# A change to a kernel

A Trainium2 kernel in raw Bass. Each change is traced through the code before it is run; then its result is given, and at the end why.

## The inputs

The reference program's inputs, by name, type and shape:

~~~text
x: float32 [8, 1024, 128]
adj: int32 [1024, 1024]
L0_gnn_mlp1_w: float32 [128, 256]
L0_gnn_mlp1_b: float32 [256]
L0_gnn_mlp2_w: float32 [256, 128]
L0_gnn_mlp2_b: float32 [128]
L0_gnn_W_fc: float32 [256, 256]
L0_gnn_a_fc: float32 [512, 1]
L0_gnn_W_hand: float32 [128, 128]
L0_gnn_a_hand: float32 [256, 1]
L1_gnn_wq: float32 [128, 128]
L1_gnn_bq: float32 [128]
L1_gnn_wk: float32 [128, 128]
L1_gnn_bk: float32 [128]
L1_gnn_wv: float32 [128, 128]
L1_gnn_bv: float32 [128]
L1_gnn_wo: float32 [128, 128]
L1_gnn_bo: float32 [128]
~~~

## The kernel

This version passes the check below. Parts that the changes do not touch are left out, as marked.

~~~python
from contextlib import ExitStack
import concourse.bass as bass
from concourse import mybir
ALU = mybir.AluOpType
ACT = mybir.ActivationFunctionType
AX = mybir.AxisListType
F32 = mybir.dt.float32
F16 = mybir.dt.float16
BF16 = mybir.dt.bfloat16
I32 = mybir.dt.int32
P = 128
BANK = 512
ALPHA = 0.2
# ... lines 14 to 16 left out
M_TOP = 60000.0
TINY = 1.0e-30
EPS = 1.0e-5
class Signal:
    def __init__(self, ctx, nc, name, per, first=0):
        self.sem, self.per, self.first = ctx.enter_context(nc.semaphore(name)), per, first
    def at(self, b, n):
        return b * self.per + (n + self.first)
class Fills:
# ... lines 26 to 33 left out
    def index(self, name, k=0):
        return self.first[name] + k
    def emptied(self, n):
        return self.nth[n] + 1
    def count(self, reader):
        return self.reader.count(reader)
def build(nc, x, adj, w1, b1, w2, b2, wfc, wfcT, afc, wh, whT, ah, wqT, bq, wkT, bk, wvT, bv, woT, bo, eye, out):
    B, N, D = x.shape
    NT = N // P
    NC = N // BANK
    TC = BANK // P
    F = w1.shape[1]
    FK = F // P
    H = 4
    HD = D // H
    GW = F + 1
    HW = D + 1
    SCALE = float(HD) ** -0.5
# ... lines 52 to 66 stand in the diff
        def ps(name, shape, dt=F32):
            return ctx.enter_context(nc.psum_tensor(name, shape, dt))
        def signal(name, per=1, first=0):
            return Signal(ctx, nc, name, per, first)
# ... lines 71 to 84 stand in the diff
        b1s = sb("b1s", [P, FK])
        b2s = sb("b2s", [P, 1])
        wqs, wks, wvs, wos = (sb(n, [P, D]) for n in ("wqs", "wks", "wvs", "wos"))
        bqs, bks = sb("bqs", [P, 1]), sb("bks", [P, 1])
# ... lines 89 to 95 stand in the diff
        minus1 = sb("minus1", [P, 1])
        xin = sb("xin", [P, NT, D])
        xT = sb("xT", [P, N])
# ... lines 99 to 108 left out
        uv = sb("uv", [P, 2, NT])
# ... lines 110 to 140 stand in the diff
        s_neg = signal("s_neg")
# ... lines 142 to 144 left out
        s_mtc = signal("s_mtc")
# ... lines 146 to 151 stand in the diff
        s_f2top = signal("s_f2top", 2)
        s_diag = signal("s_diag", 2)
        s_topn = signal("s_topn", 4)
        s_uv = signal("s_uv", 4)
# ... lines 156 to 163 stand in the diff
        s_bc = signal("s_bc", 2)
# ... lines 165 to 196 stand in the diff
            sp.sem_inc(s_out.sem, 1)
            sp.dma_start(pw[:, :, :].bitcast(I32), adj.rearrange("(t p) j -> p t j", p=P)).then_inc(s_adj.sem, 16)
            for dst, src in (
# ... lines 200 to 208 left out
                (bqs[:, :], bq.rearrange("(p o) -> p o", o=1)), (bks[:, :], bk.rearrange("(p o) -> p o", o=1)),
# ... lines 210 to 236 stand in the diff
                stack(b)
                store(b)
            sp.wait_ge(s_out.sem, 16 * B + 1)
        @block.gpsimd
        def _(pool):
            for n, (dst, value) in enumerate(((ones[:, :], 1.0), (hx[:, :, GW:GW + 1], 1.0), (h2x[:, :, HW:HW + 1], 1.0),
                                              (kst[KS:KS + 1, :, :], -1.0), (half[:, :], -0.5))):
# ... lines 244 to 255 stand in the diff
                power(b + 1, stat, s_ln, s_pow)
                power(b, stat2, s_ln2, s_pow2)
            power(B - 1, stat2, s_ln2, s_pow2)
        @block.scalar
        def _(act):
            act.sem_inc(x_act.sem, 1)
            act.sem_inc(f_act.sem, 1)
            for jt in range(NT):
                act.wait_ge(s_mtr.sem, jt + 1)
# ... lines 265 to 275 stand in the diff
                    act.wait_ge(s_p1.sem, s_p1.at(b, NT))
                nc.scalar.activation(uv[:, 0, :], hxt[:, :, 0], ACT.Exp, bias=top[:, 1:2]).then_inc(s_uv.sem, 1)
                nc.scalar.activation(uv[:, 1, :], hxt[:, :, 0], ACT.Exp, bias=top[:, 2:3],
                                     scale=ALPHA).then_inc(s_uv.sem, 1)
            def factors(b, n):
                for c in range(NC):
                    k = XF.emptied(XF.index(("f1", "f12")[n], c))
                    act.wait_ge(x_dve.sem, x_dve.at(b, k))
                    nc.scalar.activation(rrep[:, c * BANK:(c + 1) * BANK], rrep[:, c * BANK:(c + 1) * BANK],
                                         ACT.Exp, scale=1.0 - ALPHA).then_inc(s_r.sem, 1)
# ... lines 286 to 294 stand in the diff
                for hp in range(2):
                    n = 2 * s + hp
                    act.wait_ge(s_full.sem, s_full.at(b, SF.index("st", n) + 1))
                    nc.scalar.activation(pt[:, jt % 2, 2 * hp:2 * hp + 2, :].rearrange("p h c -> p (h c)"),
                                         pss[SF.index("st", n) % 2][:, :], ACT.Exp, scale=SCALE).then_inc(f_act.sem, 1)
            def body(b1, b0):
                if b0 is not None:
# ... lines 302 to 312 left out
                    for jt in range(NT):
                        x_filled(b0, "h", jt)
                        nc.scalar.activation(hx[:, jt, 0:GW], px[XF.index("h", jt) % 2][:, 0:GW],
                                             ACT.Copy).then_inc(x_act.sem, 1)
                if b1 is not None:
                    act.wait_ge(s_full.sem, s_full.at(b1, SF.index("x1T") + 1))
                    nc.scalar.activation(x1T[:, :], pss[SF.index("x1T") % 2][:, :], ACT.Copy).then_inc(f_act.sem, 1)
                if b0 is not None:
# ... lines 321 to 337 stand in the diff
                    if b0 is not None and s == R2_AT:
                        for c in range(NC):
                            x_filled(b0, "r2", c)
                            nc.scalar.activation(r2T[:, c * BANK:(c + 1) * BANK], px[XF.index("r2", c) % 2][:, :],
                                                 ACT.Relu, bias=b2s[:, :],
                                                 accum_out=r2sum[:, c:c + 1]).then_inc(x_act.sem, 1)
                    if b0 is not None and s == H2_AT:
                        for n in range(NT // 2):
                            x_filled(b0, "h2", n)
                            nc.scalar.activation(
                                h2x[:, 2 * n:2 * n + 2, 0:HW],
                                px[XF.index("h2", n) % 2][:, 0:2 * HW].rearrange("p (t f) -> p t f", t=2),
                                ACT.Copy).then_inc(x_act.sem, 1)
# ... lines 351 to 353 left out
                if b1 is not None:
# ... lines 355 to 365 stand in the diff
            body(B - 1, None)
        @block.vector
        def _(dve):
            dve.sem_inc(x_dve.sem, 1)
            dve.sem_inc(f_dve.sem, 1)
# ... lines 371 to 397 left out
            def find_top(b, n, hxt):
                done = XF.emptied(XF.index(("h", "h2")[n], (NT, NT // 2)[n] - 1))
# ... lines 400 to 403 left out
                src = x_filled(b, ("top1", "top2")[n])
                nc.vector.reduce_max(top[:, 0:1], src[:, 0:P], axis=AX.X).then_inc(x_dve.sem, 1)
                dve.wait_ge(x_dve.sem, x_dve.at(b, XF.emptied(XF.index(("top1", "top2")[n]))))
                nc.vector.tensor_scalar(top[:, 1:2], top[:, 0:1], -1.0, None, ALU.mult).then_inc(s_topn.sem, 1)
                nc.vector.tensor_scalar(top[:, 2:3], top[:, 0:1], -ALPHA, None, ALU.mult).then_inc(s_topn.sem, 1)
                for c in range(NC):
# ... lines 410 to 438 stand in the diff
                for jt in range(NT):
                    nc.vector.tensor_scalar(pw[:, jt, :], rrep[:, :], uv[:, 0, jt:jt + 1], uv[:, 1, jt:jt + 1],
                                            ALU.mult, ALU.max).then_inc(s_p1.sem, 1)
            def halves(g):
                return slice(g * NT // 2, (g + 1) * NT // 2)
# ... lines 444 to 463 stand in the diff
                    src = x_filled(b, "zT", n)
                    r = r1T[:, k, c * BANK:(c + 1) * BANK]
                    nc.vector.scalar_tensor_tensor(r, src[:, :], -1.0, r, ALU.add, ALU.add).then_inc(x_dve.sem, 1)
            def gat1_weights(b):
# ... lines 468 to 472 left out
                src = x_filled(b, "hm")
# ... lines 474 to 476 left out
                for jt in range(NT):
                    nc.vector.tensor_scalar(pw[:, jt, :], rrep[:, :], uv[:, 0, jt:jt + 1], uv[:, 1, jt:jt + 1],
                                            ALU.mult, ALU.max).then_inc(s_p2.sem, 1)
                    dve.wait_ge(s_p2.sem, s_p2.at(b, 2 * jt + 1))
                    nc.vector.scalar_tensor_tensor(pw[:, jt, :], maskT[:, jt, :], 0.0, pw[:, jt, :],
# ... lines 482 to 488 stand in the diff
                nc.vector.tensor_scalar(rden[:, tt], src[:, :, D], TINY, None, ALU.max).then_inc(s_den2.sem, 1)
                dve.wait_ge(s_den2.sem, s_den2.at(b, 2 * n + 1))
                nc.vector.reciprocal(rden[:, tt], rden[:, tt]).then_inc(s_den2.sem, 1)
                dve.wait_ge(s_den2.sem, s_den2.at(b, 2 * n + 2))
                nc.vector.tensor_tensor(x2[:, tt, :], src[:, :, 0:D], rden[:, tt].unsqueeze(2).to_broadcast([P, 2, D]),
                                        ALU.mult).then_inc(x_dve.sem, 1)
                dve.wait_ge(x_dve.sem, x_dve.at(b, XF.emptied(XF.index("att2", n))))
                for it in range(2 * n, 2 * n + 2):
                    nc.vector.scalar_tensor_tensor(x2[:, it, :], hmean[:, :], dead[:, it:it + 1], x2[:, it, :],
                                                   ALU.mult, ALU.add).then_inc(s_x2.sem, 1)
            def gat1_min(b):
                dve.wait_ge(s_x2.sem, s_x2.at(b, NT))
                nc.vector.tensor_scalar(e2, x2, 0.0, None, ALU.min).then_inc(s_min.sem, 1)
            def residual1(b):
# ... lines 503 to 508 stand in the diff
                    nc.vector.scalar_tensor_tensor(x2[:, tt, :], src, -1.0, x2[:, tt, :], ALU.add,
                                                   ALU.add).then_inc(x_dve.sem, 1)
                    dve.wait_ge(x_dve.sem, x_dve.at(b, XF.emptied(XF.index("r2n", c))))
                    nc.vector.scalar_tensor_tensor(x2[:, tt, :], x2[:, tt, :], 0.0, xin[:, tt, :], ALU.max,
                                                   ALU.add).then_inc(s_y.sem, 1)
# ... lines 514 to 521 stand in the diff
                                        bvs[:, :].unsqueeze(1).to_broadcast([P, NT, D]),
# ... lines 523 to 562 stand in the diff
                if b0 is not None:
# ... lines 564 to 574 left out
                for n in range(H * NT):
                    if b1 is not None:
                        row_max(b1, n)
                    if b0 is not None:
                        for it in range(att1_through(n - 1) // NT, att1_through(n) // NT):
                            gat0_row(b0, it)
                        if n == H * NT * 3 // 4:
# ... lines 582 to 610 stand in the diff
            body(None, 0)
# ... lines 612 to 615 left out
        def _(pe):
# ... lines 617 to 635 left out
            pe.wait_ge(s_dead.sem, NT + 2 + FK)
            def x_room(b, name, k=0):
                n = XF.index(name, k)
                if n < 2:
                    pe.wait_ge(x_act.sem, x_act.at(b, 0))
                elif XF.reader[n - 2] == "act":
                    pe.wait_ge(x_act.sem, x_act.at(b, XF.emptied(n - 2)))
                else:
                    pe.wait_ge(x_dve.sem, x_dve.at(b, XF.emptied(n - 2)))
                return px[n % 2]
# ... lines 646 to 661 left out
            def f1_rows(b, n, w, src):
                for c in range(NC):
                    dst = x_room(b, ("f1", "f12")[n], c)
                    for k in range(len(w)):
                        last = nc.tensor.matmul(dst[:, :], w[k], src[k][:, c * BANK:(c + 1) * BANK],
# ... lines 667 to 677 stand in the diff
                        dst = x_room(b, "r1", k * NC + c)
                        emptied_act(b, "xT", c)
                        nc.tensor.matmul(dst[:, :], w1s[:, k * P:(k + 1) * P], xT[:, c * BANK:(c + 1) * BANK],
# ... lines 681 to 688 left out
            def att1(b, first, end):
                for m in range(first, end):
                    it, jt = m // NT, m % NT
                    if jt == 0:
                        x_room(b, "att1", it)
                    if it == 0:
                        pe.wait_ge(s_p1.sem, s_p1.at(b, jt + 1))
                    last = nc.tensor.matmul(px[XF.index("att1", it) % 2][:, 0:GW], pw[:, jt, it * P:(it + 1) * P],
                                            hx[:, jt, 1:GW + 1], start=(jt == 0), stop=(jt == NT - 1))
                    if jt == NT - 1:
                        last.then_inc(x_full.sem, 1)
            def turn_z(b, first, end):
                for n in range(first, end):
                    k, c = n % FK, n // FK
                    dst = x_room(b, "zT", n)
                    pe.wait_ge(s_z.sem, s_z.at(b, c + 1))
                    for t in range(TC):
                        last = nc.tensor.transpose(dst[:, t * P:(t + 1) * P],
                                                   att[:, c * TC + t, k * P:(k + 1) * P], ident[:, :])
                    last.then_inc(x_full.sem, 1)
# ... lines 709 to 711 left out
                    pe.wait_ge(x_dve.sem, x_dve.at(b, XF.emptied(XF.index("zT", FK * (c + 1) - 1))))
# ... lines 713 to 729 left out
            def att2(b, it):
                if it % 2 == 0:
                    x_room(b, "att2", it // 2)
                dst = px[XF.index("att2", it // 2) % 2]
                t = it % 2
                for jt in range(NT):
                    if it == 0:
                        pe.wait_ge(s_p2.sem, s_p2.at(b, 2 * jt + 2))
                    last = nc.tensor.matmul(dst[:, t * HW:(t + 1) * HW], pw[:, jt, it * P:(it + 1) * P],
                                            h2x[:, jt, 1:HW + 1], start=(jt == 0), stop=(jt == NT - 1))
                if t == 1:
                    last.then_inc(x_full.sem, 1)
            def turn_r2(b):
                for c in range(NC):
                    dst = x_room(b, "r2n", c)
                    for t in range(TC):
                        n = c * TC + t
                        last = nc.tensor.transpose(dst[:, t * P:(t + 1) * P], r2T[:, n * P:(n + 1) * P], ident[:, :])
# ... lines 748 to 754 stand in the diff
            def queries_or_keys(b, n, w):
                dst = s_room(b, "q", n)
                pe.wait_ge(f_act.sem, f_act.at(b, SF.emptied(SF.index("x1T"))))
# ... lines 758 to 766 left out
                last.then_inc(s_full.sem, 1)
# ... lines 768 to 773 stand in the diff
                last.then_inc(s_full.sem, 1)
            def turn_max(b):
                pe.wait_ge(f_dve.sem, f_dve.at(b, SF.emptied(SF.index("max", H * NT - 1))))
                nc.tensor.transpose(po[0:H * NT, 0:P], mx[:, :], ident[:, :]).then_inc(s_mxT.sem, 1)
            def scores(b, s):
                c, jt = s // NT, s % NT
                for hp in range(2):
                    dst = s_room(b, "st", 2 * s + hp)
                    for g in range(2):
# ... lines 783 to 785 left out
                        last = nc.tensor.matmul(dst[:, g * BANK:(g + 1) * BANK], identb[:, :],
                                                maskT[:, jt, c * BANK:(c + 1) * BANK], start=False, stop=True)
                    last.then_inc(s_full.sem, 1)
# ... lines 789 to 811 stand in the diff
            def projection(b):
                dst = s_room(b, "onT")
                pe.wait_ge(f_dve.sem, f_dve.at(b, SF.emptied(SF.index("on"))))
# ... lines 815 to 823 left out
            def body(b1, b0):
# ... lines 825 to 832 left out
                if b0 is not None:
                    f1_rows(b0, 0, [wa1[:, k, :] for k in range(FK)], [r1T[:, k, :] for k in range(FK)])
                if b1 is not None:
                    queries_or_keys(b1, 1, wks)
# ... lines 837 to 845 stand in the diff
                    if b0 is not None:
# ... lines 847 to 852 stand in the diff
                        scores(b1, s)
                        if s:
# ... lines 855 to 863 stand in the diff
                            second_h(b0)
                        if s == F2_AT:
# ... lines 866 to 868 left out
                        if s >= ATT2_AT:
                            att2(b0, s - ATT2_AT)
# ... lines 871 to 876 stand in the diff
                    projection(b1)
# ... lines 878 to 881 left out
def kernel(x, adj, L0_gnn_mlp1_w, L0_gnn_mlp1_b, L0_gnn_mlp2_w, L0_gnn_mlp2_b, L0_gnn_W_fc, L0_gnn_a_fc,
# ... lines 883 to 887 left out
    def rows(a):
# ... lines 889 to 912 left out
~~~

## The check

Each version is built for the chip and then run in the instruction-level simulator with its race detector on. The run must end, and the outputs must be finite and agree with the reference within bounds. A version can fail by a data race, a semaphore race, a deadlock, NaN or inf, wrong values, a read of memory that it has not written, or a refusal by the build. The simulator fills memory that was never written with NaN and refuses most reads of bytes that still belong to an earlier tile. The race detector takes semaphore waits and drains, with what follows from them, as order. Queue order serves between TensorE's matmuls and transposes, except in the row-tile case below; on another engine it does not order a compute instruction's write after an earlier compute instruction's read, whatever the distance. It also counts as data races, when nothing orders them, two engines on one PSUM bank and 32-partition quadrant, reads included; two matmuls from different row tiles of one tiling mode into one bank and quadrant; and two Pool instructions in which different Q7 cores both read or both write the same 16 partitions, the cores being counted from each operand's start partition. A wait on an engine's compute instruction covers its earlier compute instructions. Most reads of SBUF or PSUM bytes last written under another tensor's name are refused, padding included.

## Change 1, to the kernel above

~~~diff
--- before.py
+++ after.py
@@ -52,15 +52,18 @@
     KS = 3 * HD
     assert D == P and FK == 2 and NC == 2
     XF = Fills([("xT", NC, "act"), ("r1", FK * NC, "act"), ("h", NT, "act"), ("top1", 1, "dve"),
-                ("f1", NC, "dve"), ("att1", NT, "dve"), ("zT", FK * NC, "dve"), ("r2", NC, "act"),
+                ("f1", NC, "dve"), ("att1", NT, "act"), ("zT", FK * NC, "dve"), ("r2", NC, "act"),
                 ("h2", NT // 2, "act"), ("top2", 1, "dve"), ("f12", NC, "dve"), ("hm", 1, "dve"),
                 ("att2", NT // 2, "dve"), ("r2n", NC, "dve")])
     SF = Fills([("x1T", 1, "act"), ("q", 1, "dve"), ("k", 1, "dve"), ("v", 1, "dve"), ("max", H * NT, "dve"),
                 ("st", NC * NT * 2, "act"), ("on", 1, "dve"), ("onT", 1, "act"), ("proj", 1, "dve")])
-    Z_AT, R2_AT, H2_AT, F2_AT, ATT2_AT = 1, 3, 4, 5, 8
-    AHEAD = 2
+    Z_AT, R2_AT, H2_AT, F2_AT, ATT2_AT = 1, 2, 3, 4, 9
+    AHEAD, BEHIND = 1, 1
     def att1_through(n):
-        return AHEAD * NT + (n + 1) * (NT - AHEAD) * NT // (H * NT)
+        return AHEAD * NT + (n + 1) * (NT - AHEAD - BEHIND) * NT // (H * NT)
+    LN_VAR = NT + 7
+    LN_ALL = LN_VAR + 4 + NT
+    NS = 3
     with ExitStack() as ctx:
         def sb(name, shape, dt=F32):
             return ctx.enter_context(nc.sbuf_tensor(name, shape, dt))
@@ -71,14 +74,11 @@
         ident = sb("ident", [P, P])
         identb = sb("identb", [P, P], BF16)
         ones = sb("ones", [P, P])
-        headsel = sb("headsel", [P, H])
         w1s = sb("w1s", [P, F])
         w2s = sb("w2s", [P, FK, D])
         wfx = sb("wfx", [P, FK, GW])
-        wfTs = sb("wfTs", [P, FK, F])
         wa1 = sb("wa1", [P, FK, P])
         whx = sb("whx", [P, HW])
-        whTs = sb("whTs", [P, D])
         wh1 = sb("wh1", [P, P])
         afs = sb("afs", [P, FK, 2])
         ahs = sb("ahs", [P, 2])
@@ -89,7 +89,6 @@
         bvs, bos = sb("bvs", [P, D]), sb("bos", [P, D])
         mask = sb("mask", [P, NT, N], BF16)
         maskT = sb("maskT", [P, NT, N], BF16)
-        neg = sb("neg", [P, N], BF16)
         rowtop = sb("rowtop", [P, NT])
         dead = sb("dead", [P, NT])
         half = sb("half", [P, NT])
@@ -110,31 +109,39 @@
         rrep = sb("rrep", [P, N])
         pw = sb("pw", [P, NT, N])
         rden = sb("rden", [P, NT])
+        nrden = sb("nrden", [P, NT])
         att = sb("att", [P, NT, F])
         el = sb("el", [P, NT, F])
-        stat = sb("stat", [P, 8, NT])
+        xh = el[:, NT // 2:NT, :].rearrange("p t f -> p (t f)").rearrange("p (t f) -> p t f", t=NT)
+        bn = sb("bn", [P, NT, 6])
+        stat = sb("stat", [P, 10, NT])
         x1 = sb("x1", [P, NT, D])
         x1T = sb("x1T", [P, N])
-        qkhi = sb("qkhi", [P, 2, N], F16)
-        qklo = sb("qklo", [P, 2, N], F16)
+        qp = sb("qp", [P, 2, N], F16)
+        kp = sb("kp", [P, 2, N], F16)
         qst = sb("qst", [KS + 1, H, N], F16)
         kst = sb("kst", [KS + 1, H, N], F16)
         vs = sb("vs", [P, NT, D])
-        junk = sb("junk", [P, N], BF16)
+        sm = sb("sm", [P, NS, N])
         mx = sb("mx", [P, H * NT])
+        mx16 = sb("mx16", [P, H * NT], F16)
+        nb = sb("nb", [P, H * NT])
+        den = sb("den", [P, H * NT])
         mrow = sb("mrow", [H * NT, P], F16)
         pt = sb("pt", [P, 2, H, BANK])
         oT = sb("oT", [P, N])
-        dT = sb("dT", [P, N])
-        sq2 = dT[:, :].rearrange("p (t d) -> p t d", d=D)
-        dn = sb("dn", [P, NT, H])
+        rdn = sb("rdn", [P, H * NT])
         on = sb("on", [P, NT, D])
-        y2 = sb("y2", [P, NT, D])
-        stat2 = sb("stat2", [P, 8, NT])
+        bn2 = sb("bn2", [P, NT, 6])
+        stat2 = sb("stat2", [P, 10, NT])
+        setup = pt[:, :, :, :].rearrange("p a h c -> p (a h c)")
+        wfTs = setup[:, 0:FK * F].rearrange("p (k f) -> p k f", k=FK)
+        whTs = setup[:, FK * F:FK * F + D]
+        neg = setup[:, FK * F + D:FK * F + D + N // 2].bitcast(BF16)
         px = [ps(f"px{n}", [P, BANK]) for n in range(2)]
         pss = [ps(f"pss{n}", [P, N]) for n in range(2)]
         po = ps("po", [P, BANK])
-        pd = ps("pd", [P, BANK])
+        po1 = ps("po1", [P, BANK])
         s_w = signal("s_w")
         s_adj = signal("s_adj")
         s_const = signal("s_const")
@@ -146,6 +153,7 @@
         s_wa = signal("s_wa")
         s_wac = signal("s_wac")
         s_xin = signal("s_xin", 16)
+        s_xh = signal("s_xh", 16)
         x_full = signal("x_full", XF.total)
         x_act = signal("x_act", XF.count("act"), 1)
         x_dve = signal("x_dve", XF.count("dve"), 1)
@@ -156,8 +164,8 @@
         s_r = signal("s_r", 2 * NC)
         s_p1 = signal("s_p1", NT)
         s_p2 = signal("s_p2", 2 * NT)
-        s_rden = signal("s_rden", NT)
-        s_min = signal("s_min", 3)
+        s_rden = signal("s_rden", 2 * NT)
+        s_min = signal("s_min", 1)
         s_e1 = signal("s_e1", 3)
         s_e2 = signal("s_e2", 3)
         s_z = signal("s_z", 3)
@@ -165,32 +173,31 @@
         s_den2 = signal("s_den2", 2 * (NT // 2))
         s_x2 = signal("s_x2", NT)
         s_y = signal("s_y", NC, 1)
-        s_ln = signal("s_ln", 10)
-        s_sq = signal("s_sq", 1)
+        s_ln = signal("s_ln", LN_ALL)
         s_pow = signal("s_pow", 1)
         s_full = signal("s_full", SF.total)
         f_act = signal("f_act", SF.count("act"), 1)
         f_dve = signal("f_dve", SF.count("dve"), 1)
         s_hi = signal("s_hi", 2)
-        s_stq = signal("s_stq", 16 * 3 * H)
-        s_stk = signal("s_stk", 16 * 3 * H)
+        s_stack = [signal(f"s_stack{h}", 16 * 4) for h in range(H)]
         s_go = signal("s_go", H * NT)
+        s_m16 = signal("s_m16", H * NT // 2)
+        s_nb = signal("s_nb", H * NT // 2)
+        s_den = signal("s_den", H * NT)
         s_mxT = signal("s_mxT", 1)
         s_mrow = signal("s_mrow", 1)
         s_mdma = signal("s_mdma", 16)
         s_pv = signal("s_pv", NC * NT, 1)
-        s_oT = signal("s_oT", 2 * NC)
-        s_dn = signal("s_dn", 1)
+        s_oT = signal("s_oT", NC)
         s_dnr = signal("s_dnr", 2)
         s_y2 = signal("s_y2", 1)
-        s_ln2 = signal("s_ln2", 10)
-        s_sq2 = signal("s_sq2", 1)
+        s_ln2 = signal("s_ln2", LN_ALL)
         s_pow2 = signal("s_pow2", 1)
         s_out = signal("s_out", 16, 1)
         x_nat = x.rearrange("b (t p) d -> b p t d", p=P)
         o_nat = out.rearrange("b (t p) d -> b p t d", p=P)
         N_W = 18
-        CONSTS = 7
+        CONSTS = 6
         block = ctx.enter_context(nc.Block())
         @block.sync
         def _(sp):
@@ -210,27 +217,34 @@
                 (bvs[:, :], bv), (bos[:, :], bo),
             ):
                 sp.dma_start(dst, src).then_inc(s_w.sem, 16)
+            def load_head(b):
+                sp.wait_ge(s_z.sem, s_z.at(b - 1, 2))
+                sp.dma_start(xh, x_nat[b]).then_inc(s_xh.sem, 16)
             def load_x(b):
                 sp.wait_ge(s_y.sem, s_y.at(b, 0))
                 sp.dma_start(xin[:, :, :], x_nat[b]).then_inc(s_xin.sem, 16)
             def stack(b):
-                for n, (st, parts, sig) in enumerate(((qst, (qkhi, qklo, qkhi), s_stq),
-                                                      (kst, (qkhi, qkhi, qklo), s_stk))):
-                    sp.wait_ge(f_dve.sem, f_dve.at(b, SF.emptied(SF.index("q", n))))
-                    for g, part in enumerate(parts):
-                        for h in range(H):
-                            sp.dma_start(st[g * HD:(g + 1) * HD, h, :],
-                                         part[h * HD:(h + 1) * HD, n, :]).then_inc(sig.sem, 16)
+                sp.wait_ge(f_dve.sem, f_dve.at(b, SF.emptied(SF.index("k"))))
+                for h in range(H):
+                    rows = slice(h * HD, (h + 1) * HD)
+                    for dst, src in ((qst[0:2 * HD, h, :], qp[rows, :, :]),
+                                     (kst[0:2 * HD, h, :], kp[rows, 0:1, :].to_broadcast([HD, 2, N])),
+                                     (qst[2 * HD:3 * HD, h, :], qp[rows, 0, :]),
+                                     (kst[2 * HD:3 * HD, h, :], kp[rows, 1, :])):
+                        sp.dma_start(dst, src).then_inc(s_stack[h].sem, 16)
                 sp.wait_ge(s_mrow.sem, s_mrow.at(b, 1))
                 sp.dma_start(qst[KS:KS + 1, :, :].rearrange("o h (t c) -> o (h t) c", c=P),
                              mrow[:, :]).then_inc(s_mdma.sem, 16)
             def store(b):
-                sp.wait_ge(s_ln2.sem, s_ln2.at(b, 10))
-                sp.dma_start(o_nat[b], y2[:, :, :]).then_inc(s_out.sem, 16)
+                sp.wait_ge(s_ln2.sem, s_ln2.at(b, LN_ALL))
+                sp.dma_start(o_nat[b], on[:, :, :]).then_inc(s_out.sem, 16)
+            sp.dma_start(xh, x_nat[0]).then_inc(s_xh.sem, 16)
             load_x(0)
+            load_head(1)
             load_x(1)
             with sp.Fori(0, B - 2) as b:
                 stack(b)
+                load_head(b + 2)
                 load_x(b + 2)
                 store(b)
             for b in (B - 2, B - 1):
@@ -244,12 +258,10 @@
                 nc.gpsimd.memset(dst, value).then_inc(s_const.sem, 1)
                 pool.wait_ge(s_const.sem, n + 1)
             pool.wait_ge(s_w.sem, 16 * (N_W + 1))
-            nc.gpsimd.tensor_copy(headsel[:, :], ident[:, 0:P:HD]).then_inc(s_const.sem, 1)
-            pool.wait_ge(s_const.sem, CONSTS - 1)
             nc.gpsimd.tensor_copy(identb[:, :], ident[:, :]).then_inc(s_const.sem, 1)
             pool.wait_ge(s_const.sem, CONSTS)
             def power(b, st, ln, done):
-                pool.wait_ge(ln.sem, ln.at(b, 5))
+                pool.wait_ge(ln.sem, ln.at(b, LN_VAR))
                 nc.gpsimd.tensor_tensor(st[:, 3, :], st[:, 2, :], half[:, :], ALU.pow).then_inc(done.sem, 1)
             power(0, stat, s_ln, s_pow)
             with pool.Fori(0, B - 1) as b:
@@ -265,11 +277,24 @@
                 nc.scalar.activation(maskT[:, jt, :], px[jt % 2][:, :].bitcast(BF16), ACT.Copy).then_inc(s_mtc.sem, 1)
             def x_filled(b, name, k=0):
                 act.wait_ge(x_full.sem, x_full.at(b, XF.index(name, k) + 1))
-            def elus(b, n, part):
-                act.wait_ge(s_min.sem, s_min.at(b, n + 1))
-                nc.scalar.activation(part, part, ACT.Exp).then_inc(s_e1.sem, 1)
+            def elus(b, n, part, sign):
+                nc.scalar.activation(part, part, ACT.Exp, scale=sign).then_inc(s_e1.sem, 1)
                 act.wait_ge(s_e1.sem, s_e1.at(b, n + 1))
                 nc.scalar.activation(part, part, ACT.Exp, bias=minus1[:, :]).then_inc(s_e2.sem, 1)
+            def gat0_row(b, it):
+                src = px[XF.index("att1", it) % 2]
+                act.wait_ge(s_rden.sem, s_rden.at(b, 2 * it + 2))
+                nc.scalar.activation(att[:, it, :], src[:, 0:F], ACT.Relu, scale=rden[:, it:it + 1])
+                nc.scalar.activation(el[:, it, :], src[:, 0:F], ACT.Relu,
+                                     scale=nrden[:, it:it + 1]).then_inc(x_act.sem, 1)
+                if it % (NT // 2) == NT // 2 - 1:
+                    g = it // (NT // 2)
+                    act.wait_ge(x_act.sem, x_act.at(b, XF.emptied(XF.index("att1", it))))
+                    elus(b, g, el[:, g * NT // 2:(g + 1) * NT // 2, :], -1.0)
+            def row_sum(b, n):
+                act.wait_ge(s_nb.sem, s_nb.at(b, n // 2 + 1))
+                nc.scalar.activation(sm[:, n % NS, :], sm[:, n % NS, :], ACT.Exp, bias=nb[:, n:n + 1], scale=SCALE,
+                                     accum_out=den[:, n:n + 1]).then_inc(s_den.sem, 1)
             def powers(b, n, hxt):
                 act.wait_ge(s_topn.sem, s_topn.at(b, 2 * n + 2))
                 if n == 1:
@@ -286,9 +311,6 @@
             act.wait_ge(s_w.sem, 16 * (N_W + 1))
             act.wait_ge(s_const.sem, CONSTS)
             act.wait_ge(s_wac.sem, 4)
-            def square(b, ln, done, dst, src):
-                act.wait_ge(ln.sem, ln.at(b, 3))
-                nc.scalar.activation(dst, src, ACT.Square).then_inc(done.sem, 1)
             def exps(b, s):
                 jt = s % NT
                 act.wait_ge(s_pv.sem, s_pv.at(b, max(s - 1, 0)))
@@ -321,17 +343,27 @@
                     powers(b0, 0, hx)
                 if b1 is not None:
                     act.wait_ge(s_full.sem, s_full.at(b1, SF.index("q") + 1))
-                    nc.scalar.activation(qkhi[:, 0, :], pss[SF.index("q") % 2][:, :], ACT.Identity,
+                    nc.scalar.activation(qp[:, 0, :], pss[SF.index("q") % 2][:, :], ACT.Identity,
                                          bias=bqs[:, :]).then_inc(s_hi.sem, 1)
                 if b0 is not None:
                     factors(b0, 0)
                 if b1 is not None:
                     act.wait_ge(s_full.sem, s_full.at(b1, SF.index("k") + 1))
-                    nc.scalar.activation(qkhi[:, 1, :], pss[SF.index("k") % 2][:, :], ACT.Identity,
+                    nc.scalar.activation(kp[:, 0, :], pss[SF.index("k") % 2][:, :], ACT.Identity,
                                          bias=bks[:, :]).then_inc(s_hi.sem, 1)
                 if b0 is not None:
-                    for n in range(2):
-                        elus(b0, n, el[:, n * NT // 2:(n + 1) * NT // 2, :])
+                    for it in range(AHEAD):
+                        gat0_row(b0, it)
+                for n in range(H * NT):
+                    if b1 is not None and n % 2 == 1:
+                        row_sum(b1, n - 1)
+                        row_sum(b1, n)
+                    if b0 is not None:
+                        for it in range(att1_through(n - 1) // NT, att1_through(n) // NT):
+                            gat0_row(b0, it)
+                if b0 is not None:
+                    for it in range(NT - BEHIND, NT):
+                        gat0_row(b0, it)
                 for s in range(NC * NT):
                     if b1 is not None:
                         exps(b1, s)
@@ -355,11 +387,8 @@
                     act.wait_ge(s_full.sem, s_full.at(b1, SF.index("onT") + 1))
                     nc.scalar.activation(oT[:, :], pss[SF.index("onT") % 2][:, :], ACT.Copy).then_inc(f_act.sem, 1)
                 if b0 is not None:
-                    elus(b0, 2, el[:, 0:NT // 2, :])
-                    square(b0, s_ln, s_sq, el[:, 0:NT // 2, :].rearrange("p t f -> p (t f)"),
-                           att[:, NT // 2:NT, :].rearrange("p t f -> p (t f)"))
-                if b1 is not None:
-                    square(b1, s_ln2, s_sq2, dT[:, :], on[:, :, :].rearrange("p t f -> p (t f)"))
+                    act.wait_ge(s_min.sem, s_min.at(b0, 1))
+                    elus(b0, 2, el[:, 0:NT // 2, :], 1.0)
             body(None, 0)
             with act.Fori(0, B - 1) as b:
                 body(b, b + 1)
@@ -410,29 +439,33 @@
                     src = x_filled(b, ("f1", "f12")[n], c)
                     nc.vector.tensor_scalar(rrep[:, c * BANK:(c + 1) * BANK], src[:, :], top[:, 0:1], R_TOP,
                                             ALU.add, ALU.min).then_inc(x_dve.sem, 1)
-            def norm_first(b, ln, sq_done, y, yc, sq, st):
-                nc.vector.reduce_sum(st[:, 0, :], y, axis=AX.X).then_inc(ln.sem, 1)
-                dve.wait_ge(ln.sem, ln.at(b, 1))
-                nc.vector.tensor_scalar(st[:, 1, :], st[:, 0, :], 1.0 / D, None, ALU.mult).then_inc(ln.sem, 1)
-                dve.wait_ge(ln.sem, ln.at(b, 2))
-                nc.vector.tensor_tensor(yc, y, st[:, 1, :].unsqueeze(2).to_broadcast([P, NT, D]),
-                                        ALU.subtract).then_inc(ln.sem, 1)
-                dve.wait_ge(sq_done.sem, sq_done.at(b, 1))
-                nc.vector.reduce_sum(st[:, 0, :], sq, axis=AX.X).then_inc(ln.sem, 1)
-                dve.wait_ge(ln.sem, ln.at(b, 4))
-                nc.vector.tensor_scalar(st[:, 2, :], st[:, 0, :], 1.0 / D, EPS, ALU.mult, ALU.add).then_inc(ln.sem, 1)
-            def norm_second(b, ln, pow_done, yc, st, res):
+            def norm_first(b, ln, y, bn, st):
+                for it in range(NT):
+                    nc.vector.bn_stats(bn[:, it, :], y[:, it, :]).then_inc(ln.sem, 1)
+                dve.wait_ge(ln.sem, ln.at(b, NT))
+                nc.vector.tensor_tensor(st[:, 0, :], bn[:, :, 1], bn[:, :, 4], ALU.add).then_inc(ln.sem, 1)
+                nc.vector.tensor_tensor(st[:, 1, :], bn[:, :, 1], bn[:, :, 4], ALU.subtract).then_inc(ln.sem, 1)
+                nc.vector.tensor_tensor(st[:, 4, :], bn[:, :, 2], bn[:, :, 5], ALU.add).then_inc(ln.sem, 1)
+                dve.wait_ge(ln.sem, ln.at(b, NT + 3))
+                nc.vector.tensor_scalar(st[:, 8, :], st[:, 0, :], 0.5, None, ALU.mult).then_inc(ln.sem, 1)
+                nc.vector.tensor_scalar(st[:, 5, :], st[:, 4, :], 1.0 / D, EPS, ALU.mult, ALU.add).then_inc(ln.sem, 1)
+                nc.vector.scalar_tensor_tensor(st[:, 6, :], st[:, 1, :], 0.25, st[:, 1, :], ALU.mult,
+                                               ALU.mult).then_inc(ln.sem, 1)
+                dve.wait_ge(ln.sem, ln.at(b, NT + 6))
+                nc.vector.tensor_tensor(st[:, 2, :], st[:, 5, :], st[:, 6, :], ALU.add).then_inc(ln.sem, 1)
+            def norm_second(b, ln, pow_done, y, st, res):
                 dve.wait_ge(pow_done.sem, pow_done.at(b, 1))
                 nc.vector.tensor_tensor(st[:, 4, :], st[:, 3, :], st[:, 3, :], ALU.mult).then_inc(ln.sem, 1)
-                dve.wait_ge(ln.sem, ln.at(b, 6))
+                dve.wait_ge(ln.sem, ln.at(b, LN_VAR + 1))
                 nc.vector.tensor_tensor(st[:, 5, :], st[:, 4, :], st[:, 2, :], ALU.mult).then_inc(ln.sem, 1)
-                dve.wait_ge(ln.sem, ln.at(b, 7))
+                dve.wait_ge(ln.sem, ln.at(b, LN_VAR + 2))
                 nc.vector.tensor_scalar(st[:, 6, :], st[:, 5, :], -0.5, 1.5, ALU.mult, ALU.add).then_inc(ln.sem, 1)
-                dve.wait_ge(ln.sem, ln.at(b, 8))
+                dve.wait_ge(ln.sem, ln.at(b, LN_VAR + 3))
                 nc.vector.tensor_tensor(st[:, 7, :], st[:, 3, :], st[:, 6, :], ALU.mult).then_inc(ln.sem, 1)
-                dve.wait_ge(ln.sem, ln.at(b, 9))
-                nc.vector.tensor_tensor(res, yc, st[:, 7, :].unsqueeze(2).to_broadcast([P, NT, D]),
-                                        ALU.mult).then_inc(ln.sem, 1)
+                dve.wait_ge(ln.sem, ln.at(b, LN_VAR + 4))
+                for it in range(NT):
+                    nc.vector.tensor_scalar(res[:, it, :], y[:, it, :], st[:, 8, it:it + 1], st[:, 7, it:it + 1],
+                                            ALU.subtract, ALU.mult).then_inc(ln.sem, 1)
             def gat0_weights(b):
                 dve.wait_ge(s_uv.sem, s_uv.at(b, 2))
                 dve.wait_ge(s_r.sem, s_r.at(b, NC))
@@ -444,20 +477,13 @@
             def gat0_row(b, it):
                 src = x_filled(b, "att1", it)
                 nc.vector.reciprocal(rden[:, it:it + 1], src[:, F:F + 1]).then_inc(s_rden.sem, 1)
-                dve.wait_ge(s_rden.sem, s_rden.at(b, it + 1))
-                nc.vector.tensor_scalar(att[:, it, :], src[:, 0:F], rden[:, it:it + 1], None,
-                                        ALU.mult).then_inc(x_dve.sem, 1)
-                if it % (NT // 2) == NT // 2 - 1:
-                    part = halves(it // (NT // 2))
-                    dve.wait_ge(x_dve.sem, x_dve.at(b, XF.emptied(XF.index("att1", it))))
-                    nc.vector.tensor_scalar(el[:, part, :], att[:, part, :], 0.0, None, ALU.min).then_inc(s_min.sem, 1)
+                dve.wait_ge(s_rden.sem, s_rden.at(b, 2 * it + 1))
+                nc.vector.tensor_scalar(nrden[:, it:it + 1], rden[:, it:it + 1], -1.0, None,
+                                        ALU.mult).then_inc(s_rden.sem, 1)
             def gat0_elu(b, g):
                 part = halves(g)
                 dve.wait_ge(s_e2.sem, s_e2.at(b, g + 1))
-                nc.vector.scalar_tensor_tensor(
-                    att[:, part, :].rearrange("p t f -> p (t f)"),
-                    att[:, part, :].rearrange("p t f -> p (t f)"), 0.0,
-                    el[:, part, :].rearrange("p t f -> p (t f)"), ALU.max, ALU.add).then_inc(s_z.sem, 1)
+                nc.vector.tensor_tensor(att[:, part, :], att[:, part, :], el[:, part, :], ALU.add).then_inc(s_z.sem, 1)
             def residual0(b):
                 for n in range(FK * NC):
                     k, c = n % FK, n // FK
@@ -482,7 +508,6 @@
                                                    ALU.is_ge, ALU.mult).then_inc(s_p2.sem, 1)
             x2 = att[:, 0:NT // 2, :].rearrange("p t f -> p (t f)").rearrange("p (t f) -> p t f", t=NT)
             e2 = el[:, 0:NT // 2, :].rearrange("p t f -> p (t f)").rearrange("p (t f) -> p t f", t=NT)
-            yc = att[:, NT // 2:NT, :].rearrange("p t f -> p (t f)").rearrange("p (t f) -> p t f", t=NT)
             def gat1_rows(b, n):
                 tt = slice(2 * n, 2 * n + 2)
                 src = x_filled(b, "att2", n)[:, 0:2 * HW].rearrange("p (t f) -> p t f", t=2)
@@ -503,6 +528,7 @@
                 dve.wait_ge(s_e2.sem, s_e2.at(b, 3))
                 nc.vector.scalar_tensor_tensor(x2, x2, 0.0, e2, ALU.max, ALU.add).then_inc(s_z.sem, 1)
                 dve.wait_ge(s_z.sem, s_z.at(b, 3))
+                dve.wait_ge(s_xin.sem, s_xin.at(b, 16))
                 for c in range(NC):
                     src = x_filled(b, "r2n", c)[:, :].rearrange("p (t f) -> p t f", f=D)
                     tt = slice(c * TC, (c + 1) * TC)
@@ -514,8 +540,9 @@
                 dve.wait_ge(s_y.sem, s_y.at(b, NC))
             def low_half(b, n, bias):
                 dve.wait_ge(s_hi.sem, s_hi.at(b, n + 1))
-                nc.vector.scalar_tensor_tensor(qklo[:, n, :], pss[SF.index("q", n) % 2][:, :], bias[:, :],
-                                               qkhi[:, n, :], ALU.add, ALU.subtract).then_inc(f_dve.sem, 1)
+                pair = (qp, kp)[n]
+                nc.vector.scalar_tensor_tensor(pair[:, 1, :], pss[SF.index("q", n) % 2][:, :], bias[:, :],
+                                               pair[:, 0, :], ALU.add, ALU.subtract).then_inc(f_dve.sem, 1)
             def values(b):
                 dve.wait_ge(s_full.sem, s_full.at(b, SF.index("v") + 1))
                 nc.vector.tensor_tensor(vs[:, :, :], pss[SF.index("v") % 2][:, :].rearrange("p (t f) -> p t f", f=D),
@@ -523,40 +550,46 @@
                                         ALU.add).then_inc(f_dve.sem, 1)
             def row_max(b, n):
                 m = SF.index("max", n)
-                dve.wait_ge(f_dve.sem, f_dve.at(b, SF.emptied(m) - 1))
+                if n >= NS:
+                    dve.wait_ge(s_den.sem, s_den.at(b, n - NS + 1))
                 dve.wait_ge(s_full.sem, s_full.at(b, m + 1))
                 dve.sem_inc(s_go.sem, 1)
-                nc.vector.tensor_tensor_reduce(out=junk[:, :], in0=pss[m % 2][:, :], in1=mask[:, n % NT, :],
+                nc.vector.tensor_tensor_reduce(out=sm[:, n % NS, :], in0=pss[m % 2][:, :], in1=mask[:, n % NT, :],
                                                scale=1.0, scalar=-3.0e38, op0=ALU.add, op1=ALU.max,
                                                accum_out=mx[:, n:n + 1]).then_inc(f_dve.sem, 1)
+                if n % 2 == 1:
+                    two = slice(n - 1, n + 1)
+                    dve.wait_ge(f_dve.sem, f_dve.at(b, SF.emptied(m)))
+                    nc.vector.tensor_scalar(mx16[:, two], mx[:, two], -M_TOP, M_TOP, ALU.max,
+                                            ALU.min).then_inc(s_m16.sem, 1)
+                    dve.wait_ge(s_m16.sem, s_m16.at(b, n // 2 + 1))
+                    nc.vector.tensor_scalar(nb[:, two], mx16[:, two], -SCALE, None, ALU.mult).then_inc(s_nb.sem, 1)
             def max_row(b):
                 dve.wait_ge(s_mxT.sem, s_mxT.at(b, 1))
                 nc.vector.tensor_scalar(mrow[:, :], po[0:H * NT, 0:P], -M_TOP, M_TOP, ALU.max,
                                         ALU.min).then_inc(s_mrow.sem, 1)
             def accumulated(b, c):
-                cc = slice(c * BANK, (c + 1) * BANK)
                 dve.wait_ge(s_pv.sem, s_pv.at(b, (c + 1) * NT))
-                nc.vector.tensor_copy(oT[:, cc], po[:, :]).then_inc(s_oT.sem, 1)
-                nc.vector.tensor_copy(dT[:, cc], pd[:, :]).then_inc(s_oT.sem, 1)
+                nc.vector.tensor_copy(oT[:, c * BANK:(c + 1) * BANK], (po, po1)[c][:, :]).then_inc(s_oT.sem, 1)
+            def denominators(b):
+                dve.wait_ge(s_den.sem, s_den.at(b, H * NT))
+                nc.vector.tensor_scalar(rdn[:, :], den[:, :], TINY, None, ALU.max).then_inc(s_dnr.sem, 1)
+                dve.wait_ge(s_dnr.sem, s_dnr.at(b, 1))
+                nc.vector.reciprocal(rdn[:, :], rdn[:, :]).then_inc(s_dnr.sem, 1)
             def divided(b):
-                dve.wait_ge(s_dn.sem, s_dn.at(b, 1))
-                nc.vector.tensor_scalar(dn[:, :, :], pd[:, 0:NT * H].rearrange("p (t h) -> p t h", h=H), TINY, None,
-                                        ALU.max).then_inc(s_dnr.sem, 1)
-                dve.wait_ge(s_dnr.sem, s_dnr.at(b, 1))
-                nc.vector.reciprocal(dn[:, :, :], dn[:, :, :]).then_inc(s_dnr.sem, 1)
                 dve.wait_ge(s_dnr.sem, s_dnr.at(b, 2))
                 dve.wait_ge(s_full.sem, s_full.at(b, SF.index("on") + 1))
-                nc.vector.tensor_tensor(on[:, :, :].rearrange("p t (h d) -> p (t h) d", h=H),
-                                        pss[SF.index("on") % 2][:, :].rearrange("p (g d) -> p g d", d=HD),
-                                        dn[:, :, :].rearrange("p t h -> p (t h)").unsqueeze(2)
-                                        .to_broadcast([P, NT * H, HD]), ALU.mult).then_inc(f_dve.sem, 1)
+                dve.wait_ge(s_out.sem, s_out.at(b, 0))
+                nc.vector.tensor_tensor(on[:, :, :].rearrange("p t (h d) -> p t h d", h=H),
+                                        pss[SF.index("on") % 2][:, :].rearrange("p (t h d) -> p t h d", h=H, d=HD),
+                                        rdn[:, :].rearrange("p (h t) -> p t h", h=H).unsqueeze(3)
+                                        .to_broadcast([P, NT, H, HD]), ALU.mult).then_inc(f_dve.sem, 1)
             def residual2(b):
                 dve.wait_ge(s_full.sem, s_full.at(b, SF.index("proj") + 1))
-                dve.wait_ge(s_out.sem, s_out.at(b, 0))
-                nc.vector.tensor_tensor(y2[:, :, :], pss[SF.index("proj") % 2][:, :].rearrange("p (t f) -> p t f", f=D),
+                nc.vector.tensor_tensor(on[:, :, :], pss[SF.index("proj") % 2][:, :].rearrange("p (t f) -> p t f", f=D),
                                         x1[:, :, :], ALU.add).then_inc(f_dve.sem, 1)
                 dve.wait_ge(f_dve.sem, f_dve.at(b, SF.count("dve")))
-                nc.vector.tensor_tensor(y2[:, :, :], y2[:, :, :], bos[:, :].unsqueeze(1).to_broadcast([P, NT, D]),
+                nc.vector.tensor_tensor(on[:, :, :], on[:, :, :], bos[:, :].unsqueeze(1).to_broadcast([P, NT, D]),
                                         ALU.add).then_inc(s_y2.sem, 1)
                 dve.wait_ge(s_y2.sem, s_y2.at(b, 1))
             def body(b1, b0):
@@ -582,29 +615,35 @@
                             gat0_elu(b0, 0)
                 if b1 is not None:
                     max_row(b1)
-                if b0 is not None:
+                    denominators(b1)
+                if b0 is not None:
+                    for it in range(NT - BEHIND, NT):
+                        gat0_row(b0, it)
                     gat0_elu(b0, 1)
                     residual0(b0)
                     gat1_weights(b0)
-                for c in range(NC):
-                    if b1 is not None:
-                        accumulated(b1, c)
-                    if b0 is not None and c < NC - 1:
-                        for n in range(NT // 2):
-                            gat1_rows(b0, n)
-                        gat1_min(b0)
+                if b1 is not None:
+                    accumulated(b1, 0)
+                if b0 is not None:
+                    for n in range(NT // 2 - 1):
+                        gat1_rows(b0, n)
+                if b1 is not None:
+                    accumulated(b1, 1)
+                if b0 is not None:
+                    gat1_rows(b0, NT // 2 - 1)
+                    gat1_min(b0)
                 if b1 is not None:
                     divided(b1)
                 if b0 is not None:
                     residual1(b0)
-                    norm_first(b0, s_ln, s_sq, x2, yc, e2, stat)
+                    norm_first(b0, s_ln, x2, bn, stat)
                 if b1 is not None:
                     residual2(b1)
                 if b0 is not None:
-                    norm_second(b0, s_ln, s_pow, yc, stat, x1[:, :, :])
-                if b1 is not None:
-                    norm_first(b1, s_ln2, s_sq2, y2[:, :, :], on[:, :, :], sq2, stat2)
-                    norm_second(b1, s_ln2, s_pow2, on[:, :, :], stat2, y2[:, :, :])
+                    norm_second(b0, s_ln, s_pow, x2, stat, x1)
+                if b1 is not None:
+                    norm_first(b1, s_ln2, on, bn2, stat2)
+                    norm_second(b1, s_ln2, s_pow2, on, stat2, on)
             dve.wait_ge(s_w.sem, 16 * (N_W + 1))
             dve.wait_ge(s_const.sem, CONSTS)
             dve.wait_ge(s_dead.sem, NT + 2 + FK)
@@ -667,11 +706,11 @@
                                                 start=(k == 0), stop=(k == len(w) - 1))
                     last.then_inc(x_full.sem, 1)
             def first_mlp(b):
-                pe.wait_ge(s_xin.sem, s_xin.at(b, 16))
+                pe.wait_ge(s_xh.sem, s_xh.at(b, 16))
                 for c in range(NC):
                     dst = x_room(b, "xT", c)
                     for t in range(TC):
-                        last = nc.tensor.transpose(dst[:, t * P:(t + 1) * P], xin[:, c * TC + t, :], ident[:, :])
+                        last = nc.tensor.transpose(dst[:, t * P:(t + 1) * P], xh[:, c * TC + t, :], ident[:, :])
                     last.then_inc(x_full.sem, 1)
                 for k in range(FK):
                     for c in range(NC):
@@ -748,7 +787,7 @@
                     last.then_inc(x_full.sem, 1)
             def turn_x1(b):
                 dst = s_room(b, "x1T")
-                pe.wait_ge(s_ln.sem, s_ln.at(b, 10))
+                pe.wait_ge(s_ln.sem, s_ln.at(b, LN_ALL))
                 for t in range(NT):
                     last = nc.tensor.transpose(dst[:, t * P:(t + 1) * P], x1[:, t, :], ident[:, :])
                 last.then_inc(s_full.sem, 1)
@@ -768,6 +807,8 @@
             def row_scores(b, n):
                 h, it = n // NT, n % NT
                 dst = s_room(b, "max", n)
+                if it == 0:
+                    pe.wait_ge(s_stack[h].sem, s_stack[h].at(b, 16 * 4))
                 for c in range(NC):
                     last = nc.tensor.matmul(dst[:, c * BANK:(c + 1) * BANK], qst[0:KS, h, it * P:(it + 1) * P],
                                             kst[0:KS, h, c * BANK:(c + 1) * BANK], start=True, stop=True)
@@ -789,23 +830,14 @@
             def products(b, s):
                 c, jt = s // NT, s % NT
                 pe.wait_ge(f_act.sem, f_act.at(b, SF.emptied(SF.index("st", 2 * s + 1))))
-                if c > 0 and jt == 0:
-                    pe.wait_ge(s_oT.sem, s_oT.at(b, 2 * c))
                 for h in range(H):
-                    nc.tensor.matmul(po[h * HD:(h + 1) * HD, :], vs[:, jt, h * HD:(h + 1) * HD],
-                                     pt[:, jt % 2, h, :], start=(jt == 0), stop=(jt == NT - 1),
-                                     tile_position=(0, h * HD))
-                for h in range(H):
-                    last = nc.tensor.matmul(pd[h * HD:(h + 1) * HD, :], ones[:, 0:HD], pt[:, jt % 2, h, :],
-                                            start=(jt == 0), stop=(jt == NT - 1), tile_position=(0, h * HD))
+                    last = nc.tensor.matmul((po, po1)[c][h * HD:(h + 1) * HD, :], vs[:, jt, h * HD:(h + 1) * HD],
+                                            pt[:, jt % 2, h, :], start=(jt == 0), stop=(jt == NT - 1),
+                                            tile_position=(0, h * HD))
                 last.then_inc(s_pv.sem, 1)
             def heads_out(b):
-                pe.wait_ge(s_oT.sem, s_oT.at(b, 2 * NC))
-                for it in range(NT):
-                    last = nc.tensor.matmul(pd[:, it * H:(it + 1) * H], dT[:, it * P:(it + 1) * P], headsel[:, :],
-                                            start=True, stop=True)
-                last.then_inc(s_dn.sem, 1)
                 dst = s_room(b, "on")
+                pe.wait_ge(s_oT.sem, s_oT.at(b, NC))
                 for it in range(NT):
                     last = nc.tensor.transpose(dst[:, it * P:(it + 1) * P], oT[:, it * P:(it + 1) * P], ident[:, :])
                 last.then_inc(s_full.sem, 1)
@@ -837,9 +869,6 @@
                     values(b1)
                 if b0 is not None:
                     att1(b0, 0, AHEAD * NT)
-                if b1 is not None:
-                    pe.wait_ge(s_stq.sem, s_stq.at(b1, 16 * 3 * H))
-                    pe.wait_ge(s_stk.sem, s_stk.at(b1, 16 * 3 * H))
                 for n in range(H * NT):
                     if b1 is not None:
                         row_scores(b1, n)
@@ -847,6 +876,9 @@
                         att1(b0, att1_through(n - 1), att1_through(n))
                 if b1 is not None:
                     turn_max(b1)
+                if b0 is not None:
+                    att1(b0, (NT - BEHIND) * NT, NT * NT)
+                if b1 is not None:
                     pe.wait_ge(s_mdma.sem, s_mdma.at(b1, 16))
                 for s in range(NC * NT):
                     if b1 is not None:
@@ -855,9 +887,7 @@
                             products(b1, s - 1)
                     if b0 is not None:
                         if s == Z_AT:
-                            turn_z(b0, 0, FK)
-                        if s == Z_AT + 1:
-                            turn_z(b0, FK, FK * NC)
+                            turn_z(b0, 0, FK * NC)
                         if s == R2_AT:
                             second_mlp(b0)
                         if s == H2_AT:
@@ -871,6 +901,8 @@
                 if b1 is not None:
                     products(b1, NC * NT - 1)
                 if b0 is not None:
+                    for it in range(NC * NT - ATT2_AT, NT):
+                        att2(b0, it)
                     turn_r2(b0)
                 if b1 is not None:
                     heads_out(b1)
~~~

### Trace

1. Hunks in order.
- Fills: `att1` moves to reader "act". Stage points become 1, 2, 3, 4, 9; `AHEAD, BEHIND = 1, 1`; new `LN_VAR`, `LN_ALL`, `NS`.
- Buffers: `headsel`, `junk`, `dT`, `dn`, `y2` go, and `qkhi` and `qklo` give way to `qp` and `kp`. `wfTs`, `whTs`, `neg` become views of `pt`, and `xh` a view of `el`. New: `nrden`, `bn`, `bn2`, `qp`, `kp`, `sm`, `mx16`, `nb`, `den`, `rdn`. Bank `pd` becomes `po1`.
- Signals: `s_xh`, `s_stack`, `s_m16`, `s_nb`, `s_den` come; `s_rden`, `s_min`, `s_oT`, `s_ln`, `s_ln2` change counts.
- SP: `load_head`, a four-DMA stack per head, store from `on`. Pool: one constant fewer, `LN_VAR` wait.
- ACT: `gat0_row`, `row_sum`, signed `elus`; squares go.
- DVE: bn_stats norm, shorter `gat0_row`, paired `row_max`, `denominators`, new order.
- PE: reads `xh`, waits per head, `po/po1`, att1 and att2 tails.

2. Counts. With NT=8, `norm_first` increments 8+3+3+1=15, which is `LN_VAR`. `norm_second` adds 4+8, giving 27, which is `LN_ALL`. Pool waits 15; `turn_x1` and `store` wait 27. Constants are five memsets plus `identb`, so 6. `s_rden` gets 2 per row, 16 in all. `s_oT` gets two. `s_min` gets one. All agree.

3. Does `xh` collide with `el[:, 4:8]`? The view holds 4*256=1024 elements, equal to 8*128. `load_head(b)` waits `s_z.at(b-1, 2)`, incremented by `gat0_elu(b-1,1)`, the last reader of that half. PE waits `s_xh`. ACT writes rows 4 to 7 only after `s_rden`, whose DVE producer waited for `x_full`, later in PE's queue than the transposes. SP cannot stick: `load_head(1)` needs only body 0, and `load_head(b+2)` needs `s_z` of b+1, made in the same body as `stack(b)` before `store(b)`. `xin` now has its own wait, `s_xin.at(b, 16)`, in `residual1`.

4. Setup views. 512+128+512=1152 fp32 of `pt`'s 4096, disjoint. `neg` has 512 words, 1024 bf16. All bear `pt`'s name. `pt` is first overwritten by `exps` with a non-None b1, which is after body(None, 0). DVE and PE have then passed setup and ACT has waited on their later work. The exact setup lines are left out; names and sizes fit.

5. Fill handover. For `att1` k, `x_room` asks fill n-2: it=0 asks f1 0 (dve), it=2 asks att1 0 (act), zT 0 asks att1 6 (act). ACT increments `x_act` once per row, between h and r2, in the fills' order. The first Relu has no increment; the second's covers it. DVE reads the bank by `reciprocal`, and ACT waits `2 * it + 2`, so the two never share the bank at once.

6. Does the row schedule deadlock? `att1_through(n)` = 8+(n+1)*48//32: through(-1)=8, through(15)=32, through(24)=45, through(31)=56. Rows 0 to 6 run through the loop and row 7 in the tail on all three engines. DVE's `AHEAD` row sits in omitted lines. ACT reaches row 3 at n=15 and `elus(0)` follows; DVE asks for it at n=24. PE enters row k well after the others could finish row k-2. PE then does `turn_max`, att1 row 7, and only then waits `s_mdma`; DVE's `max_row` and `denominators` come before its row 7, as `mrow` needs only `turn_max`. Open.

7. `sm` ring of 3. `row_max(3)` waits `s_den` 1, `row_sum(0)`, which waits `s_nb` 1, made after `row_max(1)`. `row_max(4)` waits `row_sum(1)`, same pair. `row_max(5)` waits `row_sum(2)`, with nb pair 2 made at n=3. `row_max(31)` waits `row_sum(28)`, pair made at 29. No cycle. Slots 0 to 2 of the next batch follow `denominators`' wait for 32, which also frees `nb`. `mx16` for an odd n waits `f_dve` of n, covering n-1. The former `junk` wait is replaced by distinct slots or by `s_den`.

8. Values of `den`. Exp(SCALE*s - SCALE*m16) with the fp16 clamped maximum matches the row put in `qst` with -1 in `kst`. Column h*NT+it matches `rdn` viewed "p (h t) -> p t h". The operand has three free dims, within an s3s3d3 form. `tensor_tensor` has one PSUM input. Legal.

9. Stack DMA. Source `qp[rows, :, :]` is 32 x 2 x N, destination 64 partitions x N: partition 2d gets hi, 2d+1 lo. `kst` gets hi twice in the same order by a zero-step source, then the third group pairs q hi with k lo. The sum is hi*hi+lo*hi+hi*lo, right. No later dim steps partitions, so the DMA warning in the Trainium skill on SBUF access patterns is not met. Unequal shapes of equal element count are already used for `mrow[:, :]` into a [1, 32, 128] view. `qp` is rewritten after PE's q(b+1), behind all four waits `16 * 4`. `qst` is rewritten after `f_dve` of k(b+1), past the old scores.

10. ELU. ACT writes relu(x) to `att` and relu(-x) to `el`; Exp with scale -1 gives exp(min(x,0)). `elus` waits on `x_act` for the last row, covering the half. DVE adds after `s_e2`. The third call keeps scale 1.0 after `s_min`. `att` rows of the next batch are written after `s_rden`, a DVE instruction later than `norm_second`'s reads of `x2`.

11. `po` and `po1`. c=1 writes a second bank, so the dropped `s_oT` wait is not needed; DVE copies po meanwhile from another bank. px 2 + pss 4 + 2 = 8 banks. The next batch's `turn_max` waits `f_dve`, after both copies. The four column tiles use separate quadrants. `products` at c=0 follow `s_mdma`, which follows `max_row`'s read of po.

12. `on` in place of `y2`. `divided` waits `s_out.at(b, 0)`; `residual2` overwrites `on` after `proj` is full, later than PE's transposes of it. The bn_stats reads finish before `norm_second` writes in place. The mean is half the sum of the two means. The variance is (M2 sum)/D + diff²/4, right for even/odd statistics of 64 each. The Trainium skill does not say the output layout of bn_stats. DVE's subtract-then-multiply takes two fp32 pointer scalars.

13. PE tail. s=9..15 runs att2 rows 0..6; `range(7, 8)` adds row 7. att2 fill 2 at s=13 waits `gat1_rows(0)`, which follows `accumulated(b1, 0)`, needing products(7), issued at s=8. Fill 3 at s=15 waits rows(1). DVE's `accumulated(1)` needs products(15), issued after the loop before any wait on rows(3). r2n 1 waits rows(3), ahead of `divided` on DVE. At s=3 and s=4 PE's waits on h2 and f12 are met by ACT and DVE work already enabled. This also closes step 6.

14. Space shrinks: about 15 KiB removed, about 13 KiB added.

15. No fault is found. The riskiest new access is the head load over `el`'s upper half, closed by `sp.wait_ge(s_z.sem, s_z.at(b - 1, 2))`; next the `sm` ring, closed by `s_den.at(b, n - NS + 1)`. The remaining doubt is the build's view of the reshaping DMA and the bn_stats layout. The forecast is a pass.

Verdict before the run: it passes the check (chance of passing: 80 in 100).

### Result

The version failed with a data race.

~~~text
PsumBankConflict: PSUM bank conflict (core 0): DVE READ(px1) and the earlier PE WRITE(px1) both use PSUM bank 1, partitions 0-31, and nothing orders them: the earlier instruction is PE instruction #280 and engine DVE is only synchronized with PE instructions through #266.
Prior Instruction I-2710 :  PE Matmult wait:S[x_act]>=R[PE_tmp_2706] out=[dt.float32@px1_set:[[512, 128], [1, 512]]] in=[dt.float32@xT_set+512:[[1024, 128], [1, 512]], dt.float32@w1s_set:[[256, 128], [1, 128]]] start_tensor_calc=True stop_tensor_calc=True tile_size=(128, 128) tile_position=(0, 0)  update:S[x_full]++1
Current Instruction I-1181 : DVE TensorScalarPtr wait:S[x_full]>=44 out=[dt.float32@att_set:[[2048, 128], [1, 512]]] in=[dt.float32@px1_set:[[512, 128], [1, 512]], -1, dt.float32@att_set:[[2048, 128], [1, 512]]] op0=AluOpType.add reverse0=False op1=AluOpType.add reverse1=False apply_transpose=False is_tensor_scalar_addr=False is_scalar_tensor_tensor=True is_tensor_tensor_scan=False negate_second_output=False  update:S[x_dve]++1
~~~

## Trying a fix

The DVE read waiting for `x_full` 44 is `residual1(0)` emptying fill 43, `r2n` 0, in px1. PE's #280 writes fill 3 of batch 1 there, `r1` with k=0, c=1; DVE is synchronized only through PE's #266. For n < 2, `x_room` waits for `x_act.at(b, 0)` alone, but the previous batch's last fills, 43 and 44, have reader "dve". Formerly `first_mlp` waited for `s_xin`, whose load followed `s_y.at(b, 0)`, hence both reads. The change put `s_xh` there; `load_head` waits only for `s_z.at(b - 1, 2)`, before `residual1`. PE needs `x_dve.at(b, 0)` before its first fills. Waiting in `x_room` supplies the bank order for both banks and leaves the head load early. `turn_x1` still waits for `s_ln` past the previous `residual2`.

~~~diff
--- before.py
+++ after.py
@@ -678,4 +678,5 @@
                 if n < 2:
                     pe.wait_ge(x_act.sem, x_act.at(b, 0))
+                    pe.wait_ge(x_dve.sem, x_dve.at(b, 0))
                 elif XF.reader[n - 2] == "act":
                     pe.wait_ge(x_act.sem, x_act.at(b, XF.emptied(n - 2)))
~~~

`x_dve.at(b, 0)` counts both `r2n` reads of the previous batch, and fills 2 and 3 follow in PE's queue. For batch 0 it is 1, given by the opening `sem_inc`. No cycle is seen: `residual1` needs only the previous body's PE and ACT work, and a load already released. Batch b's `x_dve` increments follow later PE fills. The remaining risk is another order that the old `s_xin` wait supplied, or a fault in later bodies. Chance of passing: 77 in 100.

The patched version passed the check.

The run confirms that the added `x_dve` wait removes the reported conflict and that no fault which the check finds lay behind it; the patched version was not run on a chip. The patch cures the fault: PE's first fills of a batch now follow DVE's `r2n` reads of the batch before. It gives up only the unsafe overlap of those fills with these reads. The early head load stays.

## Why change 1 failed

The deciding rule is in the code: PE must hold a new fill until its bank's last reader is done, across the wrap between batches too. Before the change, the wait on `s_xin` in `first_mlp` ordered that wrap for both banks. A chip would be harmed: PE may overwrite `r2n` before it is read, and the Trainium skill's PSUM page says that two engines at once on one bank and quadrant raise an error and spoil reads.

The trace in hindsight. Step 5 is where the fault was missed. What it says of `att1` and `zT` holds, but it tested the handover at `att1` and `zT` through the `n - 2` branches, and never the `if n < 2:` branch, nor the wrap from one batch's `r2n` to the next batch's `xT`. Step 3 saw that `xh` replaced `xin` for PE, but followed only the bytes of `el` and `xin` and did not ask what else the removed `pe.wait_ge(s_xin.sem, s_xin.at(b, 16))` ordered.

Step 6 also misstates a detail: row 0 is the `AHEAD` row, and only rows 1 to 6 run in the loop. Step 15's "No fault is found" falls with the gap in steps 3 and 5. Its doubts about the reshaping DMA and the bn_stats layout did not come true: the patched version passed with both.

To carry over. When a change replaces a semaphore wait with an earlier one, list every buffer and PSUM bank that the old wait ordered through its whole chain. For banks reused in a ring across batches, check the first fills against the readers of the previous batch's last fills.
